# A change to a kernel

A Trainium2 kernel in raw Bass. Each change is traced through the code before it is run; then its result is given, and at the end why.

## The inputs

From the reference program:

~~~python
kernel_name = 'mk_xattn_ffn_d1_seqx_r4_41db5a'
~~~

The reference program's inputs, by name, type and shape:

~~~text
x: float32 [8, 256, 256]
ctx_1024: float32 [8, 120, 256]
mask_SxS2_bk1: bool [256, 120]
mask_BxS2_bf0: bool [8, 120]
L0_xattn_Wq: float32 [256, 256]
L0_xattn_bq: float32 [256]
L0_xattn_Wk: float32 [256, 256]
L0_xattn_bk: float32 [256]
L0_xattn_Wv: float32 [256, 256]
L0_xattn_bv: float32 [256]
L0_xattn_Wo: float32 [256, 256]
L0_xattn_bo: float32 [256]
L0_ffn_router_w: float32 [256, 8]
L0_ffn_router_b: float32 [8]
L0_ffn_expert_w: float32 [8, 256, 256]
L0_ffn_expert_b: float32 [8, 256]
~~~

## The kernel

This version passes the check below. Parts that the changes do not touch are left out, as marked.

~~~python
from contextlib import ExitStack
import concourse.bass as bass
from concourse import mybir
F32 = mybir.dt.float32
F32R = mybir.dt.float32r
BF16 = mybir.dt.bfloat16
U8 = mybir.dt.uint8
U32 = mybir.dt.uint32
I32 = mybir.dt.int32
ALU = mybir.AluOpType
ACT = mybir.ActivationFunctionType
AX_X = mybir.AxisListType.X
P = 128
BIG = float(2 ** 100)
EPS = 1e-5
def xattn_moe_kernel(nc, x, ctx_in, attn_mask, key_mask, Wq, Wk, Wv, Wo, bq_bk, bv, bo,
                     router_w, router_b, expert_w, expert_b, out):
    B, T, D = x.shape
    S = key_mask.shape[0] - 8
    E = router_w.shape[1]
# ... lines 21 to 23 left out
    KC = D // P
# ... lines 25 to 29 left out
    NT = B * TH
    M0 = 8
    SB = B - 2
    NS = SB * TH
    NB = NS + E - 1
    EP = E // 2
    NU = TH * EP
    HR = 8
    CW = D + 4
    C_RS, C_NB, C_GATE, C_ID = D, D + 1, D + 2, D + 3
    CAPR = P + NS * P
    U0 = CAPR // P
# ... lines 42 to 45 left out
    with es:
        def sb(name, shape, dt=F32):
            return es.enter_context(nc.sbuf_tensor(name, shape, dt))
# ... lines 49 to 54 left out
        ind8 = sb("ind8", [P, 8])
        ind = sb("ind", [P, 2])
        iota8 = sb("iota8", [P, E])
# ... lines 58 to 72 left out
        am8 = sb("am8", [P, T], U8)
        kp8 = sb("kp8", [P, B], U8)
        amf = sb("amf", [P, T], BF16)
        kpf = sb("kpf", [P, B])
        xr = sb("xr", [P, NT, CW])
# ... lines 78 to 95 left out
        tT = sb("tT", [P, B, KC, T], BF16)
# ... lines 97 to 116 left out
        utri = sb("utri", [P, P], BF16)
        onesb = sb("onesb", [P, P], BF16)
        tri8 = sb("tri8", [P, E, E])
        j128 = sb("j128", [P, E, NS])
        jblk = sb("jblk", [P, NB])
        jrow = sb("jrow", [P, NB])
        zer = sb("zer", [P, CW])
        oh = sb("oh", [P, NT, E], BF16)
        cum = sb("cum", [P, NS + 1, E], BF16)
        tot = sb("tot", [P, E])
        cmpn = sb("cmpn", [P, E, NS])
# ... lines 128 to 133 left out
        slot = sb("slot", [P, NS], U32)
        done = sb("done", [P, NB, E + 1])
        mine = sb("mine", [P, NB, E])
        place = sb("place", [P, NB, E])
        bef = sb("bef", [P, NB])
        be = sb("be", [P, NB], I32)
        ra = sb("ra", [P, NB], I32)
        hb = sb("hb", [P, HR, CW])
        hnb = sb("hnb", [P, 2, D])
        ob = e_nat[:, 0:HR, :]
# ... lines 144 to 149 stand in the diff
        mx8 = sb("mx8", [P, TH, 8])
        ix8 = sb("ix8", [P, TH, 8], U32)
        ixf = sb("ixf", [P, TH])
        lc = sb("lc", [P, TH, E])
# ... lines 154 to 156 left out
        dT = sb("dT", [E, T])
        ps = [es.enter_context(nc.psum_tensor(f"ps{i}", [P, 512], F32)) for i in range(8)]
        TR, PJ, OV = ps[0], ps[1], ps[7]
        MX = [ps[2], ps[3]]
        ST = [ps[4], ps[5]]
        RT = ps[6]
        RTk = RT[:, :].rearrange("p (k t) -> p k t", k=KC)
        TRk = TR[:, :].rearrange("p (k t) -> p k t", k=KC)
        PJk = PJ[:, :].rearrange("p (k t) -> p k t", k=KC)
        OVg = OV[:, :].rearrange("p (g t) -> p g t", g=2)
# ... lines 167 to 188 stand in the diff
        def unit(u):
            b, n = SB + u // NU, u % NU
            return b, n // TH, n % TH, UB[u]
        TURN = [MX[0][:, 0:D], MX[1][:, 0:D]]
        PROD = [ST[0][:, 0:D], ST[1][:, 0:D]]
# ... lines 194 to 196 left out
        def _(sp):
            def load(b):
                sp.dma_start(xr[:, tiles(b), 0:D], x[b].rearrange("(h p) d -> p h d", p=P)).then_inc(s(f"d_x{b}"), 16)
            load(0)
            sp.dma_start(ctxs[:, 0, :, :], ctx_in[:, 0, :, :]).then_inc(s("d_c0"), 16)
            sp.dma_start(bqk[:, :, :], bq_bk).then_inc(s("d_bqk"), 16)
            sp.dma_start(am8[:, :], attn_mask).then_inc(s("d_mk"), 16)
            sp.dma_start(kp8[:, :], key_mask).then_inc(s("d_mk"), 16)
            load(1)
            sp.dma_start(bv_b[:, :], bv.partition_broadcast(P)).then_inc(s("d_bias"), 16)
            sp.dma_start(bo_b[:, :], bo.partition_broadcast(P)).then_inc(s("d_bias"), 16)
            sp.dma_start(rb_b[:, :], router_b.partition_broadcast(P)).then_inc(s("d_bias"), 16)
            sp.dma_start(eb[:, :], expert_b).then_inc(s("d_bias"), 16)
            sp.dma_start(r_nat[:, :, :], router_w.rearrange("(k p) e -> p k e", p=P)).then_inc(s("d_bias"), 16)
# ... lines 211 to 215 left out
            sp.wait_ge(s("c_dve"), 2)
            sp.dma_start(rows_d.rearrange("(e r) d -> r e d", e=E)[0:P],
                         zer[:, :].unsqueeze(1).to_broadcast([P, E, CW])).then_inc(s("d_z"), 16)
            sp.wait_ge(s("g_e"), EP)
# ... lines 220 to 225 left out
            sp.wait_ge(s("g_e"), KC * EP)
            sp.wait_ge(s("v_be"), 2)
            sp.wait_ge(s("d_z"), 16)
            sp.wait_ge(s("d_sc"), 16 * NS)
            for j in range(NB):
                load_block(j)
            for t in range(NS, NT):
                sp.wait_ge(s("v_dn"), (t // TH - SB) * NU + (EP - 1) * TH + t % TH + 1)
                sp.dma_start(out[t // TH, (t % TH) * P:(t % TH + 1) * P, :], xr[:, t, 0:D]).then_inc(s("d_out"), 16)
            for i in range(HR):
                sp.wait_ge(s(f"d_o{i}"), 16 * len([j for j in range(NB) if j % HR == i]))
            sp.wait_ge(s("d_out"), 16 * (NT - NS))
        @block.gpsimd
        def _(pool):
            c = s("c_pool")
            pool.memset(identf[:, :], 0.0).then_inc(c, 1)
            pool.memset(identb[:, :], 0.0).then_inc(c, 1)
# ... lines 243 to 265 stand in the diff
            pool.affine_select(out=idm[:, :], in_=idm[:, :], compare_op=ALU.not_equal, fill=1.0,
# ... lines 267 to 283 stand in the diff
                    pool.wait_ge(s("v_xn"), b)
                pool.tensor_tensor(rs1[:, :], ve1[:, :], mhalf[:, :], ALU.pow).then_inc(s("g_r1"), 1)
            def add_bo(b):
                if b == 0:
                    pool.wait_ge(s("d_bias"), 16 * 5)
                pool.wait_ge(s("v_xn"), b + 1)
                pool.tensor_tensor(xr[:, tiles(b), 0:D], xr[:, tiles(b), 0:D], bo_b[:, :].unsqueeze(1).to_broadcast([P, TH, D]),
                                   ALU.add).then_inc(s("g_xbo"), 1)
            def rsqrt2(b):
                pool.wait_ge(s("v_ve2"), b + 1)
                pool.tensor_tensor(xr[:, tiles(b), C_RS], ve2[:, :], mhalf[:, :], ALU.pow).then_inc(s("g_r2"), 1)
            def scatter(b):
                if b == 0:
                    pool.wait_ge(s("d_z"), 16)
                pool.wait_ge(s("v_slot"), b + 1)
                for t in range(TH * b, TH * b + TH):
                    pool.indirect_dma_start(rows_d, bass.IndirectOffsetOnAxis(ap=slot[:, t:t + 1], axis=0),
                                            xr[:, t, :], None).then_inc(s("d_sc"), 16)
            def store_block(j):
                pool.wait_ge(s("v_by"), j + 1)
                pool.indirect_dma_start(out_rows, bass.IndirectOffsetOnAxis(
                    ap=hb[:, j % HR, C_ID:C_ID + 1].bitcast(U32), axis=0), ob[:, j % HR, :], None,
                    bounds_check=B * T - 1, oob_is_err=False).then_inc(s(f"d_o{j % HR}"), 16)
            def split_expert_bias():
                pool.wait_ge(s("d_eb"), 32)
                pool.wait_ge(s("g_e"), 4)
                pool.tensor_copy(ebp[0:1, :, :], ebn[0:1, :, :]).then_inc(s("g_eb"), 1)
                pool.wait_ge(s("g_eb"), 1)
                pool.tensor_copy(ebp[32:33, :, :], ebn[32:33, :, :]).then_inc(s("g_eb"), 1)
# ... lines 313 to 316 left out
            def split_experts(n):
                k, e0 = n // EP, 2 * (n % EP)
                pool.wait_ge(s("d_e"), 16 * (k + 1))
                pool.tensor_copy(eH[:, k, e0:e0 + 2, :], e_nat[:, e0:e0 + 2, :]).then_inc(s("g_eH"), 1)
                pool.wait_ge(s("g_eH"), n + 1)
                pool.tensor_tensor(eL[:, k, e0:e0 + 2, :], e_nat[:, e0:e0 + 2, :],
                                   eH[:, k, e0:e0 + 2, :].bitcast(F32), ALU.subtract).then_inc(s("g_e"), 1)
            def ctx_split(b):
                if b >= 3:
                    pool.wait_ge(s("p_v"), b - 2)
                pool.tensor_copy(cH[:, b % 3, :, :], ctxs[:, b, :, :]).then_inc(s("g_cH"), 1)
                pool.wait_ge(s("g_cH"), b)
                pool.tensor_tensor(cL[:, b % 3, :, :], ctxs[:, b, :, :], cH[:, b % 3, :, :].bitcast(F32),
                                   ALU.subtract).then_inc(s("g_cL"), 1)
            def mask_table(b):
                pool.tensor_scalar(tT[:, b, :, :], amf[:, :].unsqueeze(1).to_broadcast([P, KC, T]),
                                   kpf[:, b:b + 1], None, ALU.add).then_inc(s("g_tT"), 1)
            def keys_masked(b):
                pool.wait_ge(s("a_kH"), KC * (b + 1))
                if b >= 3:
                    pool.wait_ge(s("p_st"), 2 * NQ * (b - 2))
                both = ind[:, :].unsqueeze(2).to_broadcast([P, 2, S])
                for m in range(KC):
                    a = pool.tensor_tensor(kbH[:, b % 3, m, :, :],
                                           kH[:, m, :].bitcast(F32).unsqueeze(1).to_broadcast([P, 2, S]), both, ALU.mult)
                a.then_inc(s("g_kbH"), 1)
                pool.wait_ge(s("v_kL"), b + 1)
                for m in range(KC):
# ... lines 345 to 380 stand in the diff
                 B + 1: [[13, 14], [15, 16], [17], [18], [19], [20], [], []]}
        DENSE = {B + 1: [[], [], [0], [1], [2], [3], [4], [5]]}
        SUMS = {B + 1: [[], [], [], [0], [1], [2], [3], [4, 5]]}
        LOADS = {B: [[0, 1, 2], [3, 4], [5, 6], [7, 8], [9, 10], [11, 12], [13, 14], [15, 16]],
                 B + 1: [[17, 18], [], [], [], [], [], [], []]}
        def at(table, i, f):
            return table[i][f] if i in table else []
        def left(table, n):
            return range(max(sum(table[B + 1], [])) + 1, n)
# ... lines 390 to 392 left out
        RTb = RT[:, 0:KC * T // 2].bitcast(BF16).rearrange("p (c t) -> p c t", c=KC)
        @block.tensor
        def _(pe):
# ... lines 396 to 407 left out
            def a_keys(b):
                pe.wait_ge(s("v_cL") if b == 0 else s("g_cL"), max(b, 1))
                for m in range(KC):
                    t = three(PJ[:, m * S:(m + 1) * S],
                              (lambda k: wH[:, 1, k, m * P:(m + 1) * P], lambda k: wL[:, 1, k, m * P:(m + 1) * P]),
                              (lambda k: cH[:, b % 3, k, :], lambda k: cL[:, b % 3, k, :]))
                t.then_inc(s("p_k"), 1)
            def a_values(b):
                if b == 0:
                    pe.wait_ge(s("v_w"), 3)
                t = three(TR[0:S, 0:D], (lambda k: cH[:, b % 3, k, :], lambda k: cL[:, b % 3, k, :]),
                          (lambda k: wH[:, 2, k, :], lambda k: wL[:, 2, k, :]))
                t.then_inc(s("p_v"), 1)
            def a_x_turn(b):
                pe.wait_ge(s("v_xn"), b + 1)
                turn4(lambda h, k: xn[:, h, k * P:(k + 1) * P]).then_inc(s("p_xT"), 1)
            def a_queries(b):
                pe.wait_ge(s("v_xL"), b + 1)
                if b == 0:
                    pe.wait_ge(s("v_w"), 2)
                for m in range(KC):
                    t = three(PJk[:, m, :],
                              (lambda k: wH[:, 0, k, m * P:(m + 1) * P], lambda k: wL[:, 0, k, m * P:(m + 1) * P]),
                              (lambda k: xH[:, k, :], lambda k: xL[:, k, :]))
                t.then_inc(s("p_q"), 1)
            def mx(b, i):
# ... lines 434 to 440 stand in the diff
                    if n >= 1:
                        pe.wait_ge(s("v_mx"), 2 * n - 1 + rr)
                    pe.matmul(MX[rr][:, 0:G * S], tT[:, b, 0, h * P:(h + 1) * P],
                              idm[:, :].unsqueeze(1).to_broadcast([P, G, S]), start=True, stop=False)
                for c in range(KC):
                    for rr in range(2):
                        rows = tile_row(2 * rp + rr)
                        t = pe.matmul(MX[rr][:, c * 2 * S:(c + 1) * 2 * S], qH[rows, b % 3, c, h * P:(h + 1) * P],
                                      kbH[rows, b % 3, c, :, :], start=False, stop=(c == KC - 1))
                        if c == KC - 1:
                            t.then_inc(s("p_mx"), 1)
# ... lines 452 to 457 left out
            def st(b, g):
                n = NQ * b + g
                rp, e = g // 2, g % 2
                if g == 0:
                    pe.wait_ge(s("a_T"), b + 1)
                    pe.wait_ge(s("g_kbL"), b + 1)
                    pe.wait_ge(s("v_qL"), b + 1)
                for rr in range(2):
                    if n >= 1:
                        pe.wait_ge(s("a_exp"), 2 * n - 1 + rr)
# ... lines 468 to 476 left out
            def pv(b, g):
                n = NQ * b + g
                pe.wait_ge(s("a_exp"), 2 * n + 2)
                pe.wait_ge(s("v_va"), b + 1)
# ... lines 481 to 507 left out
            def c_hidden_turn(b):
                pe.wait_ge(s("a_hn"), b + 1)
                turn4(lambda h, k: hn[:, h, k * P:(k + 1) * P]).then_inc(s("p_hT"), 1)
            def c_logits(b):
# ... lines 512 to 514 left out
                if b > SB:
                    pe.wait_ge(s("v_acc"), b - SB)
# ... lines 517 to 532 left out
            def r_gates_turn(b):
                pe.wait_ge(s("v_dsp"), b - SB + 1)
                if b > SB:
                    pe.wait_ge(s("v_acc"), b - SB)
# ... lines 537 to 539 left out
            def r_bias(b):
                pe.wait_ge(s("a_dT"), b - SB + 1)
# ... lines 542 to 551 left out
            def block_step(j):
                if j < NB:
                    pe.wait_ge(s("a_hb"), j + 1)
                    if j == 0:
                        pe.wait_ge(s("v_mx"), 2 * NP * B)
# ... lines 557 to 561 left out
                if j >= 2:
# ... lines 563 to 565 left out
                    if m == 0:
                        pe.wait_ge(s("a_exp"), 2 * NQ * B)
                        pe.wait_ge(s("g_eb"), 3)
                        pe.wait_ge(s("g_e"), KC * EP)
# ... lines 570 to 578 left out
            def dense_unit(u):
                b, p, h, bank = unit(u)
                if u == 0:
                    pe.wait_ge(s("g_e"), KC * EP)
                if u % NU == 0:
                    pe.wait_ge(s("v_hL"), b + 1)
                if u == 0:
                    pe.wait_ge(s("a_ov"), 2 * B)
                if bank is PJ:
                    pe.wait_ge(s("v_x1"), B)
                if bank is TR:
                    pe.wait_ge(s("v_hL"), B)
                before = [w for w in range(u) if UB[w] is bank]
                if before:
                    pe.wait_ge(s("v_dn"), before[-1] + 1)
                hi, lo = hidden_buf(b)
                three(bank[:, :].rearrange("p (e d) -> p e d", e=2),
                      (lambda k: hi[:, k, h * P:(h + 1) * P], lambda k: lo[:, k, h * P:(h + 1) * P]),
                      (lambda k: eH[:, k, 2 * p:2 * p + 2, :], lambda k: eL[:, k, 2 * p:2 * p + 2, :])).then_inc(s("p_dn"), 1)
# ... lines 598 to 604 stand in the diff
                for f in range(NF):
# ... lines 606 to 620 stand in the diff
                        if isM:
                            mx(M, 0)
# ... lines 623 to 629 stand in the diff
                            c_logits(R)
                    if f == 2:
                        if isC:
                            c_out_turn(C)
                        if isS:
                            st(i, 1)
                    if f == 3:
                        if isM:
                            mx(M, 1)
                        if isS:
                            pv(i, 0)
                        if isA:
                            read("v_va", A)
# ... lines 643 to 648 stand in the diff
                        if isC:
                            read("v_xL", A)
                            c_norm_turn(C)
                        if isA:
# ... lines 653 to 659 stand in the diff
                        if isC:
                            read("v_qL", A)
                            c_project(C)
                        if isR and R >= SB:
                            r_gates_turn(R)
                    if f == 6:
                        if isS:
                            st(i, 3)
                        if isR and R < SB:
# ... lines 669 to 674 stand in the diff
                        if isS:
                            pv(i, 2)
# ... lines 677 to 682 stand in the diff
                    for j in at(STEPS, i, f):
                        block_step(j)
            for j in left(STEPS, NB + 2):
# ... lines 686 to 689 left out
        def _(act):
            def block_part(j):
                if j < NB:
# ... lines 693 to 695 left out
                    act.activation(hnb[:, j % 2, :], hb[:, j % HR, 0:D], ACT.Identity, scale=hb[:, j % HR, C_RS:C_RS + 1],
                                   bias=hb[:, j % HR, C_NB:C_NB + 1]).then_inc(s("a_hb"), 1)
                if 1 <= j <= NB:
# ... lines 699 to 702 left out
                    act.activation(bH[:, m % 3, :, :], TURN[m % 2], ACT.Copy).then_inc(s("a_bH"), 1)
            def exp(b, g):
                n = NQ * b + g
                for rr in range(2):
# ... lines 707 to 709 left out
                    act.activation(pr[:, (2 * g + rr) % PR, :, :], ST[rr][0:S, :], ACT.Exp, scale=SCALE).then_inc(s("a_exp"), 1)
            def out_copy(b, half):
# ... lines 712 to 714 left out
                act.activation(ou[:, 2 * half:2 * half + 2, :], OVg, ACT.Copy).then_inc(s("a_ov"), 1)
            def keys_high(b):
                act.wait_ge(s("p_k"), b + 1)
                if b >= 1:
                    act.wait_ge(s("v_kL"), b)
                    act.wait_ge(s("g_kbH"), b)
                for m in range(KC):
                    act.activation(kH[:, m, :], PJ[:, m * S:(m + 1) * S], ACT.Identity,
                                   bias=bqk[:, 1, m:m + 1]).then_inc(s("a_kH"), 1)
            def x_high(b):
                act.wait_ge(s("p_xT"), b + 1)
                if b >= 1:
                    act.wait_ge(s("p_q"), b)
                act.activation(xH[:, :, :], TR[:, :], ACT.Copy).then_inc(s("a_xH"), 1)
            def queries_high(b):
                act.wait_ge(s("p_q"), b + 1)
                for m in range(KC):
                    act.activation(qH[:, b % 3, m, :], PJk[:, m, :], ACT.Identity,
                                   bias=bqk[:, 0, m:m + 1]).then_inc(s("a_qH"), 1)
            def gate_exp(b):
                act.wait_ge(s("v_lc"), b + 1)
                act.activation(le[:, :, :], lc[:, :, :], ACT.Exp).then_inc(s("a_le"), 1)
            def norm_high(b):
# ... lines 738 to 740 left out
                act.activation(oH[:, :, :], TR[:, :], ACT.Copy).then_inc(s("a_onH"), 1)
            def hidden_high(b):
# ... lines 743 to 745 left out
                act.activation(hidden_buf(b)[0][:, :, :], TR[:, :], ACT.Copy).then_inc(s("a_hH"), 1)
            def max_copy(b):
                act.wait_ge(s("p_T"), b + 1)
                act.activation(tT[0:M0, b, :, :], RTb[0:M0], ACT.Copy).then_inc(s("a_T"), 1)
            def hidden(b):
# ... lines 751 to 753 left out
                for h in range(TH):
                    t = TH * b + h
                    a = act.activation(hn[:, h, :], xr[:, t, 0:D], ACT.Identity, scale=xr[:, t, C_RS:C_RS + 1],
                                       bias=xr[:, t, C_NB:C_NB + 1])
                a.then_inc(s("a_hn"), 1)
# ... lines 759 to 764 stand in the diff
                act.activation(wH[:, i, :, :], w_nat[:, i, :, :], ACT.Copy).then_inc(s("a_w"), 1)
            act.dma_start(w_nat[:, 1, :, :], Wk).then_inc(s("d_w1"), 16)
            act.dma_start(w_nat[:, 0, :, :], Wq).then_inc(s("d_w0"), 16)
            act.dma_start(w_nat[:, 2, :, :], Wv).then_inc(s("d_w2"), 16)
            act.dma_start(ctxs[:, 1:B, :, :], ctx_in[:, 1:B, :, :]).then_inc(s("d_c1"), 16)
            act.dma_start(w_nat[:, 3, :, :], Wo).then_inc(s("d_w3"), 16)
            weight_high(0)
            act.wait_ge(s("d_c0"), 16)
            act.activation(cH[:, 0, :, :], ctxs[:, 0, :, :], ACT.Copy).then_inc(s("a_cH"), 1)
# ... lines 774 to 779 stand in the diff
                for f in range(NF):
# ... lines 781 to 790 stand in the diff
                        exp(i, 1)
                    if f == 3 and isA:
                        x_high(A)
                    if f == 4:
                        if isS:
                            exp(i, 2)
                        if isR:
                            gate_exp(R)
                        if isC:
                            norm_high(C)
                        if isA:
                            queries_high(A)
                    if f == 5:
                        if isS:
                            out_copy(i, 0)
                        if isR and R >= SB:
                            gates_copy(R)
# ... lines 808 to 815 stand in the diff
                        if isC:
                            hidden(C)
                    for j in at(STEPS, i, f):
                        block_part(j)
                if i == -1:
                    act.activation(rH[:, :, :], r_nat[:, :, :], ACT.Copy).then_inc(s("a_r"), 1)
            for j in left(STEPS, NB + 3):
                block_part(j)
        @block.vector
        def _(v):
            cnt = [0]
            def link(ins):
# ... lines 828 to 839 stand in the diff
                link(i)
                for h in range(TH):
                    i = v.bn_aggr(mvt[:, h, :], stt[:, h, :])
                link(i)
                v.tensor_scalar(vet[:, :], mvt[:, :, 1], EPS, None, ALU.add).then_inc(s(name), 1)
            def ln1_stats(b):
# ... lines 846 to 848 left out
                ln_stats(lambda h: xr[:, TH * b + h, 0:D], st1, mv1, ve1, "v_ve1")
            def ln1_apply(b):
                v.wait_ge(s("g_r1"), b + 1)
                if b >= 1:
                    v.wait_ge(s("p_xT"), b)
                for h in range(TH):
                    i = v.tensor_scalar(xn[:, h, :], xr[:, TH * b + h, 0:D], mv1[:, h, 0:1], rs1[:, h:h + 1],
                                        ALU.subtract, ALU.mult)
                i.then_inc(s("v_xn"), 1)
            def keys_low(bn):
                v.wait_ge(s("a_kH"), KC * (bn + 1))
                if bn >= 2:
                    v.wait_ge(s("g_kbL"), bn - 1)
                for m in range(KC):
                    i = v.scalar_tensor_tensor(out=kL[:, bn % 2, m, :], in0=PJ[:, m * S:(m + 1) * S],
                                               scalar=bqk[:, 1, m:m + 1], in1=kH[:, m, :].bitcast(F32),
                                               op0=ALU.add, op1=ALU.subtract)
                i.then_inc(s("v_kL"), 1)
            def values(bn):
                v.wait_ge(s("p_v"), bn + 1)
                if bn >= 3:
                    v.wait_ge(s("p_pv"), NQ * (bn - 2))
                v.tensor_tensor(va[:, bn % 3, :, 0, :], TR[0:S, 0:D].rearrange("p (h d) -> p h d", h=H),
                                bv_b[0:S, :].rearrange("p (h d) -> p h d", h=H), ALU.add).then_inc(s("v_va"), 1)
# ... lines 873 to 877 left out
            def x_low(bn):
                v.wait_ge(s("a_xH"), bn + 1)
                v.tensor_tensor(xL[:, :, :], TRk, xH[:, :, :].bitcast(F32), ALU.subtract).then_inc(s("v_xL"), 1)
            def queries_low(bn):
                pn = bn % 3
                v.wait_ge(s("a_qH"), KC * (bn + 1))
                if bn >= 3:
                    v.wait_ge(s("p_st"), 2 * NQ * (bn - 2))
                for m in range(KC):
                    i = v.scalar_tensor_tensor(out=qL[:, pn, m, :], in0=PJk[:, m, :], scalar=bqk[:, 0, m:m + 1],
                                               in1=qH[:, pn, m, :].bitcast(F32), op0=ALU.add, op1=ALU.subtract)
                i.then_inc(s("v_qL"), 1)
# ... lines 890 to 902 left out
            def route_choice(b):
# ... lines 904 to 913 left out
                v.wait_ge(s("a_le"), b + 1)
# ... lines 915 to 929 left out
            def blocks():
# ... lines 931 to 944 left out
                v.tensor_reduce(ra[:, :], place[:, :, :], AX_X, ALU.max).then_inc(s("v_be"), 1)
                link(v.tensor_reduce(bef[:, :], done[:, :, 1:E + 1], AX_X, ALU.add))
                v.tensor_scalar(be[:, :], bef[:, :], float(E - 1), None, ALU.min).then_inc(s("v_be"), 1)
            def maxima(b, i):
                h, rp = i // 2, i % 2
                if i == 0 and b >= 2:
                    v.wait_ge(s("p_T"), b - 1)
                for rr in range(2):
                    r = 2 * rp + rr
                    v.wait_ge(s("p_mx"), 2 * (NP * b + i) + rr + 1)
                    v.tensor_reduce(nm[:, b % 2, h, :, 2 * r:2 * r + 2],
                                    MX[rr][:, 0:G * S].rearrange("p (c e s) -> p c e s", c=KC, e=2),
                                    AX_X, ALU.max, negate=True).then_inc(s("v_mx"), 1)
            def normalise(b):
# ... lines 959 to 968 left out
                for h in range(TH):
                    v.tensor_tensor(on[:, h, :].rearrange("p (n d) -> p n d", n=H), o4[h][:, :, 0, :],
                                    rdn[:, h, :].unsqueeze(2).to_broadcast([P, H, DK]),
                                    ALU.mult).then_inc(s("v_on"), 1)
            def norm_low(b):
                v.wait_ge(s("a_onH"), b + 1)
                v.tensor_tensor(oL[:, :, :], TRk, oH[:, :, :].bitcast(F32), ALU.subtract).then_inc(s("v_onL"), 1)
            def residual(b):
                v.wait_ge(s("p_op"), b + 1)
                v.wait_ge(s("g_xbo"), b + 1)
                v.tensor_tensor(xr[:, tiles(b), 0:D], xr[:, tiles(b), 0:D], PJk, ALU.add).then_inc(s("v_x1"), 1)
                v.wait_ge(s("v_x1"), b + 1)
# ... lines 981 to 983 left out
            def hidden_offset(b):
                v.wait_ge(s("g_r2"), b + 1)
                v.scalar_tensor_tensor(out=xr[:, tiles(b), C_NB], in0=mv2[:, :, 0], scalar=-1.0,
                                       in1=xr[:, tiles(b), C_RS], op0=ALU.mult, op1=ALU.mult).then_inc(s("v_nb"), 1)
            def hidden_low(b):
                v.wait_ge(s("a_hH"), b + 1)
                hi, lo = hidden_buf(b)
                v.tensor_tensor(lo[:, :, :], TRk, hi[:, :, :].bitcast(F32), ALU.subtract).then_inc(s("v_hL"), 1)
            def block_part(j):
# ... lines 993 to 999 left out
                if j >= 3:
# ... lines 1001 to 1004 left out
                    v.scalar_tensor_tensor(out=ob[:, m % HR, :], in0=PROD[m % 2], scalar=hb[:, m % HR, C_GATE:C_GATE + 1],
                                           in1=hb[:, m % HR, 0:D], op0=ALU.mult, op1=ALU.add).then_inc(s("v_by"), 1)
            def dense_part(u):
                b, p, h, bank = unit(u)
                v.wait_ge(s("v_dsp"), b - SB + 1)
                v.wait_ge(s("p_dn"), u + 1)
                for e in range(2):
                    i = v.scalar_tensor_tensor(out=xr[:, TH * b + h, 0:D], in0=bank[:, e * D:(e + 1) * D],
                                               scalar=dsp[:, b % 2, h, 2 * p + e:2 * p + e + 1],
                                               in1=xr[:, TH * b + h, 0:D], op0=ALU.mult, op1=ALU.add)
                    if e == 0:
                        link(i)
                i.then_inc(s("v_dn"), 1)
                v.wait_ge(s("v_dn"), u + 1)
            def weight_low(n):
                i = ORDER[n]
                v.wait_ge(s("a_w"), n + 1)
                v.tensor_tensor(wL[:, i, :, :], w_nat[:, i, :, :], wH[:, i, :, :].bitcast(F32), ALU.subtract).then_inc(s("v_w"), 1)
            ln1_stats(0)
# ... lines 1024 to 1059 stand in the diff
                            route_logits(R)
                    if f == 4:
                        if isC:
                            norm_low(C)
# ... lines 1064 to 1075 stand in the diff
                        if isM:
                            maxima(M, 3)
                        if isR and R < SB:
                            slots(R)
                        if R == SB - 1:
                            blocks()
                    if f == 7:
                        if isR and R >= SB:
                            add_bias(R)
                            v.wait_ge(s("v_acc"), R - SB + 1)
                        if isC:
                            hidden_offset(C)
                        if isM:
                            empty_rows(M)
# ... lines 1090 to 1103 left out
def _layouts(np, inputs):
    i = {n.replace("L0_xattn_", "").replace("L0_ffn_", ""): np.asarray(a) for n, a in inputs.items()}
    D, H = i["Wq"].shape[0], 16
# ... lines 1107 to 1110 left out
    B, S = ctx.shape[1:]
# ... lines 1112 to 1138 left out
~~~

## The check

Each version is built for the chip and then run in the instruction-level simulator with its race detector on. The run must end, and the outputs must be finite and agree with the reference within bounds. A version can fail by a data race, a semaphore race, a deadlock, NaN or inf, wrong values, a read of memory that it has not written, or a refusal by the build. The simulator fills memory that was never written with NaN and refuses most reads of bytes that still belong to an earlier tile. The race detector takes semaphore waits and drains, with what follows from them, as order. Queue order serves between TensorE's matmuls and transposes, except in the row-tile case below; on another engine it does not order a compute instruction's write after an earlier compute instruction's read, whatever the distance. It also counts as data races, when nothing orders them, two engines on one PSUM bank and 32-partition quadrant, reads included; two matmuls from different row tiles of one tiling mode into one bank and quadrant; and two Pool instructions in which different Q7 cores both read or both write the same 16 partitions, the cores being counted from each operand's start partition. A wait on an engine's compute instruction covers its earlier compute instructions. Most reads of SBUF or PSUM bytes last written under another tensor's name are refused, padding included.

## Change 1, to the kernel above

~~~diff
--- before.py
+++ after.py
@@ -144,6 +144,7 @@
         ebn = sb("ebn", [33, E, D])
         ebp = sb("ebp", [33, E, D], F32R)
         oner = sb("oner", [33, P], F32R)
+        warm = sb("warm", [P, 512], BF16)
         bH = sb("bH", [P, 3, KC, P], F32R)
         bL = sb("bL", [P, 3, KC, P], F32R)
         lg = sb("lg", [P, TH, E])
@@ -167,22 +168,23 @@
         ORDER = (1, 0, 2, 3)
         def tile_row(r):
             return slice(32 * r, 32 * r + 32)
-        NCONST = 25
+        NCONST = 12
+        NLATE = 13
         S_ = {}
         def s(name):
             if name not in S_:
                 S_[name] = sem(name)
             return S_[name]
         for n in ("d_w0 d_w1 d_w2 d_w3 d_e d_bqk d_mk d_bias d_z d_c0 d_c1 d_out d_sc "
-                  "c_pool c_dve p_dn v_dn a_T a_dT a_w v_w g_eH g_e g_mk g_tT g_cH g_cL g_kbH g_kbL "
+                  "c_pool c_late c_warm c_dve p_dn v_dn a_T a_dT a_w v_w g_eH g_e g_mk g_tT g_cH g_cL g_kbH g_kbL "
                   "g_r1 g_r2 p_xT p_q p_k p_v p_st p_pv p_mx p_T p_ot p_on p_op p_hT p_lg p_dT p_bs "
-                  "a_xH a_qH a_cH a_kH a_exp a_onH a_hH a_hn a_le "
+                  "a_tT a_xH a_qH a_cH a_kH a_exp a_onH a_hH a_hn a_le "
                   "v_ve1 v_xn v_xL v_qL v_cL v_kL v_va v_mx v_on v_onL v_x1 v_ve2 v_nb v_hL v_lc v_oh v_dsp v_acc "
                   "a_ov g_xbo a_r v_r p_rk v_slot v_be d_eb g_eb a_hb p_bT a_bH v_bL p_by v_by "
                   "dve").split() + [f"d_x{b}" for b in range(B)] + [f"d_hb{i}" for i in range(HR)] + [f"d_o{i}" for i in range(HR)]:
             s(n)
         block = es.enter_context(nc.Block())
-        ITER = range(-2, B + 2)
+        ITER = range(-1, B + 2)
         def hidden_buf(b):
             return (xH, xL) if b == B - 1 else (hH, hL)
         UB = [(OV, PJ)[n % 2] for n in range(NU)] + [(OV, PJ, TR)[n % 3] for n in range(NU)]
@@ -243,23 +245,7 @@
             pool.memset(idm[:, :], 0.0).then_inc(c, 1)
             pool.memset(ind8[:, :], 1.0).then_inc(c, 1)
             pool.memset(mhalf[:, :], -0.5).then_inc(c, 1)
-            pool.iota(iota8[:, :], pattern=[[1, E]], base=0, channel_multiplier=0,
-                      allow_small_or_imprecise_dtypes=True).then_inc(c, 1)
-            pool.memset(utri[:, :], 1.0).then_inc(c, 1)
-            pool.memset(tri8[:, :, :], 1.0).then_inc(c, 1)
-            pool.memset(onesb[:, :], 1.0).then_inc(c, 1)
-            pool.iota(j128[:, :, :], pattern=[[CAPR, E], [P, NS]], base=P, channel_multiplier=0,
-                      allow_small_or_imprecise_dtypes=True).then_inc(c, 1)
-            pool.iota(jrow[:, :], pattern=[[P, NB]], base=0, channel_multiplier=0,
-                      allow_small_or_imprecise_dtypes=True).then_inc(c, 1)
-            pool.iota(cum[:, 0, :], pattern=[[U0, E]], base=1, channel_multiplier=0,
-                      allow_small_or_imprecise_dtypes=True).then_inc(c, 1)
-            pool.iota(xr[:, :, C_ID].bitcast(I32), pattern=[[P, NT]], base=0, channel_multiplier=1).then_inc(c, 1)
-            pool.memset(ebp[:, :, :].bitcast(F32), 0.0).then_inc(c, 1)
-            pool.memset(oner[:, :].bitcast(F32), 1.0).then_inc(c, 1)
-            pool.iota(jblk[:, :], pattern=[[1, NB]], base=0, channel_multiplier=0,
-                      allow_small_or_imprecise_dtypes=True).then_inc(c, 1)
-            pool.wait_ge(c, 16)
+            pool.wait_ge(c, 5)
             for m in (identf, identb):
                 pool.affine_select(out=m[:, :], in_=m[:, :], compare_op=ALU.not_equal, fill=1.0,
                                    base=0, pattern=[[-1, P]], channel_multiplier=1).then_inc(c, 1)
@@ -267,17 +253,36 @@
                                base=-M0, pattern=[[-1, S]], channel_multiplier=1).then_inc(c, 1)
             pool.affine_select(out=ind8[:, :], in_=ind8[:, :], compare_op=ALU.is_ge, fill=0.0,
                                base=0, pattern=[[-DK, 8]], channel_multiplier=1).then_inc(c, 1)
-            pool.wait_ge(c, 20)
+            pool.wait_ge(c, 9)
             pool.tensor_copy(sel[:, :, :], idm[:, :].unsqueeze(1).to_broadcast([P, M0, S])).then_inc(c, 1)
             pool.affine_select(out=ind8[:, :], in_=ind8[:, :], compare_op=ALU.is_ge, fill=0.0,
                                base=DK - 1, pattern=[[DK, 8]], channel_multiplier=-1).then_inc(c, 1)
-            pool.wait_ge(c, 21)
+            pool.wait_ge(c, 10)
             pool.affine_select(out=sel[:, :, :], in_=sel[:, :, :], compare_op=ALU.not_equal, fill=1.0,
                                base=0, pattern=[[-1, M0], [0, S]], channel_multiplier=1).then_inc(c, 1)
-            pool.affine_select(out=utri[:, :], in_=utri[:, :], compare_op=ALU.is_gt, fill=0.0,
-                               base=0, pattern=[[1, P]], channel_multiplier=-1).then_inc(c, 1)
-            pool.affine_select(out=tri8[:, :, :], in_=tri8[:, :, :], compare_op=ALU.is_gt, fill=0.0,
-                               base=0, pattern=[[1, E], [-1, E]], channel_multiplier=0).then_inc(c, 1)
+            def late_constants():
+                n = s("c_late")
+                pool.iota(iota8[:, :], pattern=[[1, E]], base=0, channel_multiplier=0,
+                          allow_small_or_imprecise_dtypes=True).then_inc(n, 1)
+                pool.memset(utri[:, :], 1.0).then_inc(n, 1)
+                pool.memset(tri8[:, :, :], 1.0).then_inc(n, 1)
+                pool.memset(onesb[:, :], 1.0).then_inc(n, 1)
+                pool.iota(j128[:, :, :], pattern=[[CAPR, E], [P, NS]], base=P, channel_multiplier=0,
+                          allow_small_or_imprecise_dtypes=True).then_inc(n, 1)
+                pool.iota(jrow[:, :], pattern=[[P, NB]], base=0, channel_multiplier=0,
+                          allow_small_or_imprecise_dtypes=True).then_inc(n, 1)
+                pool.iota(jblk[:, :], pattern=[[1, NB]], base=0, channel_multiplier=0,
+                          allow_small_or_imprecise_dtypes=True).then_inc(n, 1)
+                pool.iota(cum[:, 0, :], pattern=[[U0, E]], base=1, channel_multiplier=0,
+                          allow_small_or_imprecise_dtypes=True).then_inc(n, 1)
+                pool.iota(xr[:, :, C_ID].bitcast(I32), pattern=[[P, NT]], base=0, channel_multiplier=1).then_inc(n, 1)
+                pool.memset(oner[:, :].bitcast(F32), 1.0).then_inc(n, 1)
+                pool.memset(ebp[:, :, :].bitcast(F32), 0.0).then_inc(n, 1)
+                pool.wait_ge(n, NLATE - 2)
+                pool.affine_select(out=utri[:, :], in_=utri[:, :], compare_op=ALU.is_gt, fill=0.0,
+                                   base=0, pattern=[[1, P]], channel_multiplier=-1).then_inc(n, 1)
+                pool.affine_select(out=tri8[:, :, :], in_=tri8[:, :, :], compare_op=ALU.is_gt, fill=0.0,
+                                   base=0, pattern=[[1, E], [-1, E]], channel_multiplier=0).then_inc(n, 1)
             def rsqrt1(b):
                 pool.wait_ge(s("v_ve1"), b + 1)
                 if b >= 1:
@@ -345,36 +350,37 @@
                     a = pool.tensor_tensor(kbL[:, b % 3, m, :, :],
                                            kL[:, b % 2, m, :].unsqueeze(1).to_broadcast([P, 2, S]), both, ALU.mult)
                 a.then_inc(s("g_kbL"), 1)
+            rsqrt1(0)
             pool.wait_ge(s("c_dve"), 4)
-            pool.wait_ge(s("d_mk"), 32)
-            pool.tensor_scalar(amf[:, :], am8[:, :], -BIG, None, ALU.mult).then_inc(s("g_mk"), 1)
-            pool.tensor_scalar(kpf[:, :], kp8[:, :], -BIG, None, ALU.mult).then_inc(s("g_mk"), 1)
+            keys_masked(0)
+            pool.wait_ge(s("d_c1"), 16)
+            ctx_split(1)
             pool.wait_ge(s("g_mk"), 2)
-            mask_table(0)
+            mask_table(1)
+            add_bo(0)
             for i in ITER:
                 A, M, C = i + 2, i + 1, i - 1
                 if A < B:
                     rsqrt1(A)
                     keys_masked(A)
                     add_bo(A)
-                if i == -2:
-                    pool.wait_ge(s("d_c1"), 16)
-                    ctx_split(1)
-                if 0 <= i + 2 < B - 1:
+                if i + 2 < B - 1:
                     mask_table(i + 3)
-                    if i >= -1:
-                        ctx_split(i + 3)
+                    ctx_split(i + 3)
+                if i == -1:
+                    late_constants()
                 for n in {-1: [0, 1], 0: [2, 3], 1: [4], 2: [5], 3: [6], 4: [7]}.get(i, []):
                     split_experts(n)
                 if i == 0:
+                    pool.wait_ge(s("c_late"), NLATE)
                     split_expert_bias()
-                if 0 <= i - 2 < SB:
-                    scatter(i - 2)
                 if i == B:
                     for j in range(EARLY):
                         store_block(j)
                 if 0 <= C < B:
                     rsqrt2(C)
+                if 0 <= i - 2 < SB:
+                    scatter(i - 2)
             for j in range(EARLY, NB):
                 store_block(j)
         STEPS = {B: [[], [0], [1, 2], [3, 4], [5, 6], [7, 8], [9, 10], [11, 12]],
@@ -434,7 +440,7 @@
                 h, rp = i // 2, i % 2
                 if i == 0:
                     pe.wait_ge(s("g_kbH"), b + 1)
-                    pe.wait_ge(s("g_tT"), b + 1)
+                    pe.wait_ge(s("g_tT") if b else s("a_tT"), max(b, 1))
                     pe.wait_ge(s("a_qH"), KC * (b + 1))
                 n = NP * b + i
                 for rr in range(2):
@@ -598,7 +604,19 @@
             def read(name, b, per=1):
                 if 0 <= b < B:
                     pe.wait_ge(s(name), per * (b + 1))
+            def keep_warm(n):
+                for _ in range(n):
+                    pe.matmul(ST[0][:, :], warm[:, 0:P], warm[:, :], start=True, stop=True)
+            pe.wait_ge(s("c_warm"), 1)
+            keep_warm(18)
+            pe.wait_ge(s("v_w"), 1)
+            a_keys(0)
             pe.wait_ge(s("c_pool"), NCONST)
+            a_x_turn(0)
+            keep_warm(6)
+            read("v_kL", 0)
+            a_queries(0)
+            a_values(0)
             for i in ITER:
                 A, M, C, R = i + 2, i + 1, i - 1, i - 2
                 isA, isM, isS, isC, isR = (0 <= n < B for n in (A, M, i, C, R))
@@ -606,15 +624,13 @@
                     if f == 0:
                         if isC:
                             pv(C, 3)
+                        if isA:
+                            read("v_x1", R)
+                            read("v_qL", M)
+                            a_keys(A)
                         if isR:
                             read("v_onL", R)
                             c_hidden_turn(R)
-                        if isA:
-                            read("v_x1", R)
-                            read("v_qL", M)
-                            if i == -2:
-                                pe.wait_ge(s("v_w"), 1)
-                            a_keys(A)
                         if isS:
                             st(i, 0)
                     if f == 1:
@@ -623,7 +639,10 @@
                         if isA:
                             read("v_hL", R)
                             read("v_xL", M)
+                            read("v_va", M)
                             a_values(A)
+                        if i == -1:
+                            keep_warm(2)
                         if isR:
                             if R == 0:
                                 pe.wait_ge(s("v_r"), 1)
@@ -643,6 +662,9 @@
                             if isC:
                                 pe.wait_ge(s("v_on"), TH * C + 1)
                             a_x_turn(A)
+                        if i == -1:
+                            mx(M, 2)
+                            keep_warm(3)
                     if f == 4:
                         if isS:
                             st(i, 2)
@@ -653,7 +675,7 @@
                             read("v_kL", A)
                             a_queries(A)
                     if f == 5:
-                        if isM:
+                        if isM and i >= 0:
                             mx(M, 2)
                         if isS:
                             pv(i, 1)
@@ -669,6 +691,8 @@
                             r_ranks(R)
                         if isM:
                             mx(M, 3)
+                        if i == -1:
+                            keep_warm(4)
                         if isR and R >= SB:
                             r_bias(R)
                     if f == 7:
@@ -677,6 +701,8 @@
                         if isM:
                             read("v_slot", R)
                             turn_max(M)
+                        if i == -1:
+                            keep_warm(3)
                     for u in at(DENSE, i, f):
                         dense_unit(u)
                     load_experts(at(LOADS, i, f))
@@ -759,6 +785,13 @@
             def gates_copy(b):
                 act.wait_ge(s("p_dT"), b - SB + 1)
                 act.activation(dT[:, :], RT[0:E, 0:T], ACT.Copy).then_inc(s("a_dT"), 1)
+            def masks():
+                act.wait_ge(s("d_mk"), 32)
+                act.activation(amf[:, :], am8[:, :], ACT.Copy, scale=-BIG).then_inc(s("g_mk"), 1)
+                act.activation(kpf[:, :], kp8[:, :], ACT.Copy, scale=-BIG).then_inc(s("g_mk"), 1)
+                act.wait_ge(s("g_mk"), 2)
+                act.activation(tT[:, 0, :, :], amf[:, :].unsqueeze(1).to_broadcast([P, KC, T]), ACT.Identity,
+                               bias=kpf[:, 0:1]).then_inc(s("a_tT"), 1)
             def weight_high(n):
                 i = ORDER[n]
                 act.wait_ge(s(f"d_w{i}"), 16)
@@ -774,6 +807,11 @@
             weight_high(1)
             weight_high(2)
             act.wait_ge(s("d_bqk"), 16)
+            keys_high(0)
+            x_high(0)
+            masks()
+            queries_high(0)
+            weight_high(3)
             for i in ITER:
                 A, M, C, R = i + 2, i + 1, i - 1, i - 2
                 isA, isM, isS, isC, isR = (0 <= n < B for n in (A, M, i, C, R))
@@ -781,10 +819,10 @@
                     if f == 0:
                         if isC:
                             out_copy(C, 1)
+                        if isA:
+                            keys_high(A)
                         if isR:
                             hidden_high(R)
-                        if isA:
-                            keys_high(A)
                         if isS:
                             exp(i, 0)
                     if f == 2 and isS:
@@ -808,8 +846,6 @@
                     if f == 6:
                         if isS:
                             exp(i, 3)
-                        if i == -2:
-                            weight_high(3)
                     if f == 7:
                         if isM:
                             max_copy(M)
@@ -828,12 +864,11 @@
                 cnt[0] += 1
                 ins.then_inc(s("dve"), 1)
                 v.wait_ge(s("dve"), cnt[0])
+            v.memset(warm[:, :], 1.0).then_inc(s("c_warm"), 1)
             v.memset(zer[:, 0:C_ID], 0.0)
             v.memset(zer[:, C_ID:CW].bitcast(U32), 2 * B * T).then_inc(s("c_dve"), 1)
             v.memset(va[:, :, :, 1, :], 1.0).then_inc(s("c_dve"), 1)
             v.memset(done[:, :, 0:1], 1.0).then_inc(s("c_dve"), 1)
-            v.wait_ge(s("c_pool"), NCONST)
-            v.tensor_reduce(ind[:, :], ind8[:, :].rearrange("p (r e) -> p e r", e=2), AX_X, ALU.add).then_inc(s("c_dve"), 1)
             def ln_stats(src, stt, mvt, vet, name):
                 for h in range(TH):
                     i = v.bn_stats(stt[:, h, :], src(h))
@@ -1024,36 +1059,43 @@
             weight_low(0)
             v.wait_ge(s("a_cH"), 1)
             v.tensor_tensor(cL[:, 0, :, :], ctxs[:, 0, :, :], cH[:, 0, :, :].bitcast(F32), ALU.subtract).then_inc(s("v_cL"), 1)
+            v.wait_ge(s("c_pool"), NCONST)
+            v.tensor_reduce(ind[:, :], ind8[:, :].rearrange("p (r e) -> p e r", e=2), AX_X, ALU.add).then_inc(s("c_dve"), 1)
+            ln1_apply(0)
             weight_low(1)
-            ln1_apply(0)
+            v.wait_ge(s("d_bqk"), 16)
+            keys_low(0)
+            x_low(0)
             weight_low(2)
-            v.wait_ge(s("d_bqk"), 16)
+            queries_low(0)
+            v.wait_ge(s("d_bias"), 16 * 5)
+            values(0)
             for i in ITER:
                 A, M, C, R = i + 2, i + 1, i - 1, i - 2
                 isA, isM, isS, isC, isR = (0 <= n < B for n in (A, M, i, C, R))
                 for f in range(NF):
                     if f == 0:
-                        if isA and A:
+                        if isA:
                             ln1_stats(A)
+                        if isA:
+                            keys_low(A)
                         if isR:
                             hidden_low(R)
-                        if isA:
-                            keys_low(A)
                     if f == 1:
                         if isM:
                             maxima(M, 0)
                         if isA:
-                            if A == 0:
-                                v.wait_ge(s("d_bias"), 16 * 5)
                             values(A)
                     if f == 2:
-                        if isA and A:
+                        if isA:
                             ln1_apply(A)
                         if isC:
                             normalise(C)
                     if f == 3:
                         if isM:
                             maxima(M, 1)
+                        if i == -1:
+                            maxima(M, 2)
                         if isA:
                             x_low(A)
                         if isR:
@@ -1064,12 +1106,14 @@
                         if isA:
                             queries_low(A)
                     if f == 5:
-                        if isM:
+                        if isM and i >= 0:
                             maxima(M, 2)
                         if isR:
+                            if R == 0:
+                                v.wait_ge(s("c_late"), NLATE)
                             route_choice(R)
                     if f == 6:
-                        if i == -2:
+                        if i == -1:
                             weight_low(3)
                         if isC:
                             residual(C)
~~~

### Trace

1. Hunks in order.
   - New SBUF tile `warm` [128,512] bf16 (1 KiB per partition).
   - `NCONST` 25→12, new `NLATE`=13; semaphores `c_late`, `c_warm`, `a_tT`; `ITER` starts at -1.
   - Pool: eleven constants and two selects move from `c_pool` to `c_late` in `late_constants()`; the early waits become 5, 9, 10.
   - Pool: `rsqrt1(0)`, `keys_masked(0)`, `ctx_split(1)`, `mask_table(1)`, `add_bo(0)` peeled; masks leave Pool; `scatter` goes after `rsqrt2`.
   - PE: `mx` waits `a_tT` for b=0; `keep_warm` into ps4; batch 0 peeled; `a_keys` before `c_hidden_turn`; a `v_va` wait; `mx(0,2)` early.
   - ACT: `masks()`, peeled batch 0, `weight_high(3)` early, `keys_high` before `hidden_high`.
   - DVE: `warm` memset, `ind` reduction later, batch 0 peeled, `keys_low` before `hidden_low`, `maxima(0,2)` early, `c_late` wait, `weight_low(3)` at i=-1.

2. Do the constant counts agree? identf, identb, idm, ind8, mhalf make 5. The four selects make 9, `sel` copy 10, `ind8` second select 11, `sel` select 12. `wait_ge(c, 10)` covers the copy that the last select rewrites. `NCONST` = 12 matches. Late: iota8, utri, tri8, onesb, j128, jrow, jblk, cum, xr id, oner, ebp are 11; `NLATE - 2` = 11, and two selects give 13. Both agree.

3. Sizes: 19 blocks (loads reach 18) and eight expert splits give KC=2, E=8, NS=12, SB=6, B=8, TH=2.

4. Can a reader reach a late constant too early? DVE waits `c_late` 13 before `route_choice(0)` at i=2. Independently, `late_constants()` precedes Pool's `rsqrt1(2)` at i=0, and DVE waits `g_r1` 3 in `ln1_apply(2)`; a wait on an engine's compute instruction covers that engine's earlier compute instructions. PE's ranking and block steps come at i=2 and later, behind DVE. Pool waits 13 before `split_expert_bias`, which overwrites `ebp`. `scatter` reads the id column after that wait. The only routing-sounding DVE call before i=0 f2 is `empty_rows(0)`; its body is left out and is not guessed at. The id iota writes only column `C_ID`, while loads and `add_bo` touch 0:D.

5. Is the prologue acyclic? PE `a_keys(0)` waits `v_w` 1 and `v_cL` 1, which need only DMAs, `a_w` 1 and `a_cH` 1. DVE then waits `c_pool` 12, which Pool reaches on its own, writes `ind` (`c_dve`: zer 1, va 2, done 3, ind 4), and `ln1_apply(0)` waits `g_r1` 1. Pool's `rsqrt1(0)` sits before the `c_dve` 4 wait and needs `v_ve1` 1 from `ln1_stats(0)`. PE turns x after `v_xn` 1. ACT: `keys_high(0)` on `p_k` 1, `x_high(0)` on `p_xT` 1, masks on `d_mk` 32, `queries_high(0)` on `p_q` 1. DVE `weight_low(1)` gives `v_w` 2, then `keys_low(0)`, `x_low(0)`, `weight_low(2)` for `v_w` 3. PE `a_queries(0)` needs `v_kL` 1, `v_xL` 1, `v_w` 2; `a_values(0)` needs `v_w` 3, which DVE reaches before it blocks on `a_qH` 2. Every wait is met.

6. PSUM reuse in the prologue. PJ: keys are read by ACT, then DVE (`v_kL` follows `a_kH` 2); `read("v_kL", 0)` precedes the queries. TR: `v_xL` 1 inside `a_queries(0)` precedes `a_values(0)`. At i=-1, `read("v_qL", 0)` protects PJ from `a_keys(1)`, and the new `read("v_va", M)` protects TR from `a_values(1)` against DVE's `values(0)`. Without that read nothing printed between them would order it; with it the place is ordered.

7. Does `keep_warm` collide on ps4? It writes the full bank with K=128. ACT reads ST only in `exp`, from i=0; PROD comes much later. The last warm matmuls are at i=-1 f7, then `st(0,0)` on the same queue. The row-tile rule concerns different row tiles of one tiling mode; a 128-row matmul is another mode than a 32-row one, and the Trainium skill's PSUM page says matmul writes land in issue order. The printed `mx` relies on the same mix in one bank. The opening flag of `st` is in left-out lines. `warm` is written by DVE before `c_warm` 1, and its 512-column fp32 product fills exactly one 2 KiB bank.

8. Mask on ACT: are operands and waits right? `amf` = Copy(-BIG·u8) in bf16 is exact for 0 or 1; `kpf` is fp32. The ScalarE page of the Trainium skill gives func(scale·in+bias), with bias a per-partition pointer. `g_mk` 2 separates these from the Identity that reads them, and Pool waits `g_mk` 2 before `mask_table(1)`. PE for b=0 waits `a_tT` 1. For b≥1 `g_tT` is now one lower: table 1 gives 1, table b gives b, and `max(b,1)` = b. Loop trips: i=-1 makes table 2, i=4 makes table 7. `max_copy(0)` overwrites tT rows 0:8 after `p_T` 1, which follows the mx reads and hence `a_tT`.

9. ctx_split: split 1 in the prologue, 2 at i=-1, up to 7 at i=4. `g_cL` reaches b after split b, as `a_keys` expects. Split 3 at i=0 waits `p_v` 1, already given.

10. Trip i=-1 with A=1, M=0. PE: `a_keys(1)`, `mx(0,0)`, `a_values(1)`, `mx(0,1)`, `a_x_turn(1)`, `mx(0,2)`. The last waits `v_mx` 3 then 4, from `maxima(0,1)`. DVE: `maxima(0,0)`, `values(1)`, `ln1_apply(1)`, `maxima(0,1)`, `maxima(0,2)`, `x_low(1)`. `a_x_turn(1)` needs `v_xn` 2 and `v_va` 2, both before DVE blocks on `mx(0,2)`. At f5 both sides skip index 2, and f6 does index 3, so `p_mx` and `v_mx` keep their order. No cycle.

11. Buffers across i=-1: `x_high(1)` waits `p_q` 1 before rewriting xH; `x_low(1)` follows through `a_xH` 2. `keys_high(1)` waits `v_kL` 1 and `g_kbH` 1. `ln1_apply(1)` waits `p_xT` 1. `ln1_stats(1)` has guards in left-out lines, with unchanged relative order.

12. Does `rH` still see a landed `r_nat`? No direct `d_bias` wait is printed on ACT. DVE waits 80 before `values(0)`, giving `v_va` 1, which PE reads at i=-1 f1 before `a_x_turn(1)`; ACT `x_high(1)` waits that `p_xT` 2 before `rH`. Ordered by that chain.

13. Middle trip i=2: A=4, M=3, C=1, R=0. `a_keys(4)` waits `v_x1` 1 and `v_qL` 4, both from trip 1. ACT and DVE swap in the same way, so keys precede hidden on all three. `rsqrt2(1)` waits `v_ve2` 2 from f6 `residual(1)`; `scatter(0)` waits `v_slot` 1 from f6 `slots(0)`, later on DVE. `hidden_offset(1)` at f7 needs only `g_r2` 2. Next trip's `rsqrt1(5)` follows `scatter(0)`, which needs nothing from that trip. The last scatter is batch 5 at i=7; at i=8 none is due.

14. `weight_high(3)` needs only `d_w3`; `weight_low(3)` at i=-1 waits `a_w` 4, before any projection at i=1.

15. Weighing: no printed line shows a fault. The riskiest new access is `a_values(1)` into TR over DVE's read in `values(0)`, closed by `read("v_va", M)`. Residual doubt lies in left-out bodies, such as `empty_rows` or an unseen `g_tT` count. The forecast is a pass.

Verdict before the run: it passes the check (chance of passing: 84 in 100).

### Result

The version passed the check. It also gave the right result on a Trainium2 chip.

## Why change 1 passed

A near version failed with a data race:

~~~text
PsumBankConflict: PSUM bank conflict (core 0): PE WRITE(ps0) and the earlier DVE READ(ps0) both use PSUM bank 0, partitions 0-31, and nothing orders them: the earlier instruction is DVE instruction #23 and engine PE is only synchronized with DVE instructions through #22.
Prior Instruction I-4073 : DVE TensorTensor wait:S[p_v]>=1 out=[dt.float32@va_set:[[1536, 120], [32, 16], [1, 16]]] in=[dt.float32@ps0_set:[[512, 120], [1, 256]], dt.float32@bv_b_set:[[256, 120], [1, 256]]] op=AluOpType.add  update:S[v_va]++1
[cut]
~~~

From that version to this one:

~~~diff
--- before.py
+++ after.py
@@ -640,4 +640,5 @@
                             read("v_hL", R)
                             read("v_xL", M)
+                            read("v_va", M)
                             a_values(A)
                         if i == -1:
~~~

The easiest place to break was bank ps0 (`TR`) between the new prologue and the trip i = -1. The prologue runs `a_x_turn(0)`, then `a_values(0)`, so the last reader of `TR` there is DVE's `values(0)`, with `in=TR[0:S, 0:D]`. The next PE write to the bank is `a_values(1)`. `read("v_xL", M)` covers only `x_low(0)`, which comes earlier on DVE, and `read("v_qL", M)` before `a_keys(1)` reaches only `queries_low(0)`, just before `values(0)`. The added `read("v_va", M)` waits for `v_va` 1, which `values(0)` itself raises.

The near version differs by that line alone. Its message names the reader: DVE instruction #23, I-4073, waiting `S[p_v]>=1`, reading ps0, adding `bv_b`, raising `va`. That is `values(0)`. PE was synchronized through #22, likely the end of `queries_low(0)`. The PE write is not named; it is likely `a_values(1)`.

In the old loop, values came before the x turn in each trip, and `read("v_va", A)` ahead of `a_x_turn(A)` protected the bank. That line still serves the loop trips, but it comes too late for `a_values(1)`.

The rule, one PSUM bank and 32-partition quadrant shared by two unordered engines, is stated by the check and the message; the Trainium skill's PSUM page calls it a hardware error.

The trace in hindsight. The forecast was right. Step 6 decided it: it named DVE's `values(0)` against `a_values(1)` in TR and said that without the new read "nothing printed between them would order it"; the near version's message bears this out. Steps 4, 7, 11 and 13 leaned on left-out lines: the body of `empty_rows`, the opening of `st`, the guards of `ln1_stats`, and the place where `v_ve2` is raised, which step 13 took to be `residual`. The pass settles for the simulator the doubts about `empty_rows` and the `g_tT` count; the chip's right result is separate evidence.

To carry over. When a peeled prologue changes the order in which stages use a shared PSUM bank, find the bank's new last reader and check that the first loop write waits for that reader, for example on its own semaphore or on one raised by a later compute instruction of its engine, since the loop's existing waits may cover only earlier readers.
